# A change to a kernel

A Trainium2 kernel in raw Bass. Each change is traced through the code before it is run; then its result is given, and at the end why.

## The inputs

The reference program's inputs, by name, type and shape:

~~~text
x: float32 [2, 2048, 640]
ctx_2048: float32 [2, 154, 1024]
fside_Bx4x4_0: float32 [2, 4, 4]
L0_xattn_w_q: float32 [640, 640]
L0_xattn_w_k: float32 [1024, 640]
L0_xattn_w_v: float32 [1024, 640]
L0_xattn_w_k_ip: float32 [1024, 640]
L0_xattn_w_v_ip: float32 [1024, 640]
L0_xattn_w_out: float32 [640, 640]
L0_xattn_b_out: float32 [640]
~~~

## The kernel

This version passes the check below. Parts that the changes do not touch are left out, as marked.

~~~python
from contextlib import ExitStack
import numpy as np
import concourse.bass as bass
from concourse import mybir
F32 = mybir.dt.float32
F32R = mybir.dt.float32r
BF16 = mybir.dt.bfloat16
ALU = mybir.AluOpType
ACT = mybir.ActivationFunctionType
AX_X = mybir.AxisListType.X
P = 128
BATCHES, SEQ, D = 2, 2048, 640
CTX, CTX_D = 154, 1024
HEADS, DH = 20, 32
IP = 8
DUMMIES = 4
TEXT = CTX - IP
REM = TEXT - P
TAIL = REM + IP
NEG = -10000.0
SCALE = float(np.float32(1.0) / np.sqrt(np.float32(DH)))
KC = D // P
CC = CTX_D // P
GROUPS = HEADS // 4
QB = 256
QT = QB // P
BLOCKS = BATCHES * SEQ // QB
PER_BATCH = BLOCKS // BATCHES
VW = DH + 1
HALF = D // 2
ROW_MASK, ROW_MAX = 96, 104
STACK = 120
GRID_W, GRID_H = 64, 32
SET_A, SET_B = (0, 1, 2), (3, 4)
FRONT, BACK, NEXT = "front", "back", "next"
STEPS = [
    (BACK, "AUX", 0), (BACK, "S", 3, 0), (FRONT, "Q", 0), (BACK, "S", 3, 1), (FRONT, "Q", 1), (BACK, "S", 4, 0),
    (FRONT, "Q", 2), (BACK, "S", 4, 1), (FRONT, "Q", 3), (BACK, "ST", 0, 0), (BACK, "ST", 0, 1), (BACK, "AUX", 1),
# ... lines 39 to 42 left out
    (BACK, "ST", 4, 0), (BACK, "ST", 4, 1), (BACK, "PV", 3, 0), (BACK, "ST", 4, 2), (BACK, "PV", 3, 1),
    (NEXT, "X", 0), (BACK, "PV", 4, 0), (BACK, "PV", 4, 1), (FRONT, "S", 0, 0), (NEXT, "X", 1), (FRONT, "S", 0, 1),
    (BACK, "AT", 0), (FRONT, "S", 1, 0), (BACK, "AT", 1), (BACK, "O", 0, 0), (FRONT, "S", 1, 1), (NEXT, "X", 2),
    (BACK, "O", 0, 1), (FRONT, "S", 2, 0), (BACK, "O", 1, 0), (FRONT, "S", 2, 1), (BACK, "O", 1, 1),
]
# ... lines 48 to 53 stand in the diff
    return sum(table.get(s[1], 0) for s in STEPS if s[0] == stage)
GEN_F, GEN_B, GEN_N = (uses(stage, GENERAL) for stage in (FRONT, BACK, NEXT))
SC_F, SC_B = uses(FRONT, SCORES), uses(BACK, SCORES)
GEN_ALL = GEN_F + GEN_B + GEN_N
class Iteration:
    def __init__(self, t, stages, front_batch, back_batch):
        self.t, self.stages = t, stages
        self.front, self.back, self.next = (stage in stages for stage in (FRONT, BACK, NEXT))
        self.batch = {FRONT: front_batch, BACK: back_batch, NEXT: None}
# ... lines 63 to 89 left out
def attention_kernel(nc, x, ctx, boxes, wq, wk, wv, wk_ip, wv_ip, wo, b_out,
                     c_ident, c_grid, c_rows, c_ones, c_pick, out):
    x_rows = x.rearrange("b s d -> (b s) d")
    out_rows = out.rearrange("b s d -> (b s) d")
    mask_dram = nc.dram_tensor("mask_scratch", (IP, BATCHES * SEQ), F32, kind="Internal").ap()
    with ExitStack() as stack:
        def sb(name, shape, dt=F32, where=stack):
            return where.enter_context(nc.sbuf_tensor(name, shape, dt))
# ... lines 98 to 151 stand in the diff
        gen_freed = sem("general_bank_freed")
        q_ready, qh_done = sem("q_product"), sem("q_hi_ready")
        stack_in = [sem("stack_a_in"), sem("stack_b_in")]
        s_ready, s_freed = sem("scores_ready"), sem("maxima_taken")
        split_hi, split_done = sem("max_hi_ready"), [sem("max_a_split"), sem("max_b_split")]
        aux_ready, aux_in = sem("maxima_transposed"), [sem("aux_a_in"), sem("aux_b_in")]
        st_ready, exp_done = sem("scores_t_ready"), sem("exp_done")
        pv_ready, recip_done, norm_done, att_done = sem("pv_ready"), sem("recip_done"), sem("normalised"), sem("attn_ready")
        at_ready, ah_done, al_done = sem("attn_transposed"), sem("at_hi_ready"), sem("at_lo_ready")
        o_ready, out_done = sem("out_product"), sem("out_ready")
        stored = sem("dram_stored")
        xr_loaded, xr_ready = sem("x_res_loaded"), sem("x_res_biased")
# ... lines 164 to 222 stand in the diff
                    if it.back:
                        sp.wait_ge(gen_freed, it.gen_after("AUX", n))
                        for i, g in enumerate(groups):
                            src = aux_rows[n][16 * i:16 * (i + 1), :].bitcast(F32).unsqueeze(1).to_broadcast([16, 4, QB])
                            sp.dma_start(q_stack[ROW_MAX:STACK, 4 * g:4 * g + 4, :].bitcast(F32), src
                                         ).then_inc(aux_in[n], 16)
                    if n == 0 and it.next:
                        sp.wait_ge(xt_ready, t * NX + NX)
                        sp.dma_start(x_in[:], x_rows[bass.ds(t * QB + QB, QB), :].rearrange("(a p) d -> p a d", p=P)
                                     ).then_inc(x_loaded, 16)
                if it.back:
# ... lines 234 to 239 stand in the diff
                        sp.wait_ge(gen_freed, it.gen_after("Q", g1 - 1))
                        if it.back:
                            sp.wait_ge(st_ready, 15 * t - 15 + 3 * g1)
                        for row, part in STACK_PARTS:
                            src = q_hi if part == "hi" else q_lo
                            for j in range(4):
                                sp.dma_start(q_stack[row:row + DH, 4 * g0 + j:4 * g1:4, :].bitcast(F32),
                                             src[DH * j:DH * (j + 1), g0:g1, :].bitcast(F32)).then_inc(stack_in[n], 16)
# ... lines 248 to 253 stand in the diff
                        sp.dma_start(out_rows[bass.ds(t * QB - QB + qt * P, P), :], out_sb[:, qt, :]).then_inc(stored, 16)
            iterations(sp, body)
            sp.wait_ge(stored, 16 * (BATCHES + QT * BLOCKS))
        @block.gpsimd
        def _(pool):
            nc.gpsimd.memset(max_parts[0][:].bitcast(mybir.dt.uint32), 0).then_inc(s_fill, 1)
# ... lines 260 to 266 stand in the diff
                for stage, kind, args, gen, sc in it.steps():
                    if kind == "PV":
                        g, qt = args
                        if (g, qt) == (3, 0):
                            pool.wait_ge(xr_loaded, t * 16)
                            nc.gpsimd.tensor_tensor(x_res[:], x_res[:], bias[:].unsqueeze(1).to_broadcast([P, QT, D]),
                                                    ALU.add).then_inc(xr_ready, 1)
                        pool.wait_ge(norm_done, t * 10 - 10 + 2 * g + qt + 1)
                        nc.gpsimd.tensor_tensor(attn[:, qt, P * g:P * (g + 1)].rearrange("p (h d) -> p h d", d=DH),
                                                o_both[:, qt, 0:4, :], o_both[:, qt, 4:8, :], ALU.add
                                                ).then_inc(att_done, 1)
            iterations(pool, body)
        @block.scalar
# ... lines 280 to 310 stand in the diff
                nc.scalar.activation(xt_hi[:, c0:c1, :].rearrange("p c q -> p (c q)"), ps[:, 0:(c1 - c0) * QB], ACT.Copy
                                     ).then_inc(xh_done, 1)
            for u in range(NX):
# ... lines 314 to 321 stand in the diff
                        x_high(args[0], t * NX + NX + args[0] + 1, bank_a)
                    if kind == "Q":
                        g = args[0]
                        n = 0 if g in SET_A else 1
                        act.wait_ge(q_ready, t * GROUPS + g + 1)
                        if it.back:
                            act.wait_ge(stack_in[n], t * (16 * N_STACK_DMAS))
                        nc.scalar.activation(q_hi[:, g, :], bank_a[:, 0:QB], ACT.Copy).then_inc(qh_done, 1)
                    if kind == "ST":
                        g, u = args
                        act.wait_ge(st_ready, t * 15 - 15 + 3 * g + u + 1)
                        src = scores_t[(3 * g + u) % 2]
                        if u < 2:
                            dst = p_main[:, g % 2, 2 * u:2 * u + 2, :].rearrange("p h q -> p (h q)")
                            nc.scalar.activation(dst, src[:], ACT.Exp).then_inc(exp_done, 1)
                        else:
                            nc.scalar.activation(p_tail[:, g % 2, :], src[:, 0:QB], ACT.Exp).then_inc(exp_done, 1)
                    if kind == "AT":
                        qt = args[0]
# ... lines 341 to 346 stand in the diff
            box, xs, ys = small[0:8, 0:4], small[0:8, 8:8 + GRID_W], small[0:8, 8 + GRID_W:8 + GRID_W + GRID_H]
# ... lines 348 to 354 stand in the diff
            nc.vector.scalar_tensor_tensor(out=gx, in0=xs, scalar=box[:, 2:3], in1=gx, op0=ALU.is_le, op1=ALU.mult)
            nc.vector.scalar_tensor_tensor(out=gy, in0=ys, scalar=box[:, 3:4], in1=gy, op0=ALU.is_le, op1=ALU.mult
                                           ).then_inc(s_msk, 1)
            dve.wait_ge(s_msk, 2)
# ... lines 359 to 364 stand in the diff
                    dve.wait_ge(s_ctx_tr, u + 1)
                    nc.vector.tensor_copy(ctx_t[:, 4 * half:4 * half + 4, b * TEXT:b * TEXT + P],
                                          bank[u][:].rearrange("p (c k) -> p c k", c=4)).then_inc(s_ctx_t, 1)
            dve.wait_ge(s_ctx_tr, 5)
            rest = bank[4][:, 0:CC * BATCHES * TAIL].rearrange("p (c k) -> p c k", c=CC)
            nc.vector.tensor_copy(rest_t[:], rest)
# ... lines 371 to 390 stand in the diff
                    for b in range(BATCHES):
                        w = (c1 - c0) // BATCHES
                        last = nc.vector.scalar_tensor_tensor(
# ... lines 394 to 410 stand in the diff
                nc.vector.tensor_tensor(xt_lo[:, c0:c1, :].rearrange("p c q -> p (c q)"), ps[:, 0:(c1 - c0) * QB],
                                        xt_hi[:, c0:c1, :].bitcast(F32).rearrange("p c q -> p (c q)"),
                                        ALU.subtract).then_inc(gen_freed, 1)
            for u in range(NX):
# ... lines 415 to 420 stand in the diff
                        x_low(args[0], t * NX + NX + args[0] + 1, bank_a)
                    if kind == "Q":
                        g = args[0]
                        dve.wait_ge(qh_done, t * GROUPS + g + 1)
                        nc.vector.tensor_tensor(q_lo[:, g, :], bank_a[:, 0:QB], q_hi[:, g, :].bitcast(F32),
                                                ALU.subtract).then_inc(gen_freed, 1)
                    if kind == "S":
                        g, qt = args
                        for pair in range(2):
                            dve.wait_ge(s_ready, it.sc0 + sc + pair + 1)
                            src = scores[(sc + pair) % 2][:, 0:2 * CTX].rearrange("p (h k) -> p h k", h=2)
                            dst = neg_max[:, qt, g, 4 * pair:4 * pair + 4].rearrange("p (h s) -> p h s", s=2)
                            nc.vector.tensor_reduce(dst[:, :, 0], src[:, :, 0:TEXT], AX_X, ALU.max, negate=True)
                            nc.vector.tensor_reduce(dst[:, :, 1], src[:, :, TEXT:CTX], AX_X, ALU.max, negate=True
                                                    ).then_inc(s_freed, 1)
                        for n, groups in enumerate((SET_A, SET_B)):
                            if (g, qt) == (groups[-1], QT - 1):
                                c0, c1 = 8 * groups[0], 8 * (groups[-1] + 1)
                                parts = max_parts[n][:, :, 0:2 * (c1 - c0)].rearrange("p a (m e) -> p a m e", e=2)
                                whole = neg_max[:].rearrange("p a g e -> p a (g e)")[:, :, c0:c1]
                                dve.wait_ge(s_freed, it.sc0 + sc + 2)
                                nc.vector.tensor_copy(parts[:, :, :, 0], whole).then_inc(split_hi, 1)
                                dve.wait_ge(split_hi, t * 2 + (1 if n == 0 else 0))
                                nc.vector.tensor_tensor(parts[:, :, :, 1], whole, parts[:, :, :, 0].bitcast(F32),
                                                        ALU.subtract).then_inc(split_done[n], 1)
# ... lines 446 to 450 left out
                    if kind == "PV":
# ... lines 452 to 454 left out
                        both = product[qt][:, 0:8 * VW].rearrange("p (e d) -> p e d", d=VW)
                        nc.vector.reciprocal(inv_den[:, qt, :], both[:, :, DH]).then_inc(recip_done, 1)
# ... lines 457 to 459 left out
                        nc.vector.tensor_tensor(o_both[:, qt, :, :], both[:, :, 0:DH],
                                                inv_den[:, qt, :].unsqueeze(2).to_broadcast([P, 8, DH]), ALU.mult
                                                ).then_inc(norm_done, 1)
                    if kind == "AT":
                        qt = args[0]
                        for u, (c0, c1) in enumerate(AT_CHUNKS):
                            dve.wait_ge(ah_done, t * 4 - 4 + 2 * qt + u + 1)
                            nc.vector.tensor_tensor(at_lo[:, qt, P * c0:P * c1], scores_t[u][:, 0:P * (c1 - c0)],
                                                    at_hi[:, qt, P * c0:P * c1].bitcast(F32), ALU.subtract
                                                    ).then_inc(al_done, 1)
                    if kind == "O":
                        qt, half = args
                        if (qt, half) == (0, 0):
                            dve.wait_ge(xr_ready, t + 0)
                        dve.wait_ge(o_ready, t * 4 - 4 + 2 * qt + half + 1)
# ... lines 475 to 480 stand in the diff
            pe.wait_ge(s_ident, 16)
            pe.wait_ge(s_ctx, 16 * 5)
            for b in range(BATCHES):
                for half in range(2):
                    for c in range(4):
                        last = nc.tensor.transpose(bank[2 * b + half][:, P * c:P * (c + 1)],
                                                   ctx_main[:, b, P * (4 * half + c):P * (4 * half + c + 1)], ident[:])
                    last.then_inc(s_ctx_tr, 1)
            n = BATCHES * TAIL
# ... lines 490 to 532 stand in the diff
                    for qt in range(QT):
                        at = (c - c0) * QB + qt * P
                        last = nc.tensor.transpose(ps[:, at:at + P], x_in[:, qt, P * c:P * (c + 1)], ident[:])
                last.then_inc(xt_ready, 1)
            pe.wait_ge(x_loaded, 16)
# ... lines 538 to 541 left out
            def free_general(it, gen):
                pe.wait_ge(gen_freed, it.gen0 + gen - 1)
            def split_product(ps, lhs_hi, lhs_lo, rhs_hi, rhs_lo):
                terms = [(l, r, c) for c in range(KC) for l, r in ((lhs_hi, rhs_hi), (lhs_lo, rhs_hi), (lhs_hi, rhs_lo))]
                for i, (l, r, c) in enumerate(terms):
                    last = nc.tensor.matmul(ps, l(c), r(c), start=(i == 0), stop=(i == len(terms) - 1))
# ... lines 548 to 554 stand in the diff
                        if args[0] == 0:
                            pe.wait_ge(x_loaded, t * 16 + 32)
                        free_general(it, gen)
                        transpose_x(args[0], bank_a)
                    if kind == "Q":
                        g = args[0]
                        if g == 0:
                            pe.wait_ge(gen_freed, it.gen0 + 0)
                        free_general(it, gen)
                        cols = slice(P * g, P * (g + 1))
                        split_product(bank_a[:, 0:QB],
                                      lambda c: wq_hi[:, c, cols], lambda c: wq_lo[:, c, cols],
                                      lambda c: xt_hi[:, c, :], lambda c: xt_lo[:, c, :]).then_inc(q_ready, 1)
                    if kind == "S":
# ... lines 569 to 573 left out
                        for pair in range(2):
                            if it.back or sc + pair >= 2:
                                pe.wait_ge(s_freed, it.sc0 + sc + pair - 1)
                            for i in range(2):
                                h = 4 * g + 2 * pair + i
                                last = nc.tensor.matmul(scores[(sc + pair) % 2][:, i * CTX:(i + 1) * CTX],
                                                        q_stack[0:ROW_MAX, h, P * qt:P * (qt + 1)],
                                                        k_stack[batch][0:ROW_MAX, h, :], start=True, stop=True)
                            last.then_inc(s_ready, 1)
                    if kind == "AUX":
# ... lines 584 to 586 left out
                        for qt in range(QT):
                            last = nc.tensor.transpose(bank_a[0:max_cols[n], P * qt:P * (qt + 1)],
                                                       max_parts[n][:, qt, :].bitcast(F32), ident[:])
                        last.then_inc(aux_ready, 1)
                    if kind == "ST":
# ... lines 592 to 597 left out
                        ps = scores_t[(3 * g + u) % 2]
                        if u < 2:
                            for i in range(2):
                                h = 4 * g + 2 * u + i
                                last = nc.tensor.matmul(ps[:, QB * i:QB * (i + 1)], k_stack[batch][0:STACK, h, 0:P],
                                                        q_stack[0:STACK, h, :], start=True, stop=True)
                        else:
                            for i in range(4):
                                h = 4 * g + i
                                last = nc.tensor.matmul(ps[:, 0:QB], k_tail[batch][0:STACK, h, :],
                                                        q_stack[0:STACK, h, :], start=(i == 0), stop=(i == 3))
                        last.then_inc(st_ready, 1)
                    if kind == "PV":
# ... lines 611 to 618 left out
                        for j in range(4):
                            last = nc.tensor.matmul(product[qt][:, VW * j:VW * (j + 1)], p_main[:, g % 2, j, queries],
                                                    v_main[batch][:, 4 * g + j, :], start=False, stop=(j == 3))
                        last.then_inc(pv_ready, 1)
                    if kind == "AT":
                        qt = args[0]
                        pe.wait_ge(att_done, t * 10 - 1 + qt)
                        for u, (c0, c1) in enumerate(AT_CHUNKS):
                            if qt > 0:
                                pe.wait_ge(al_done, t * 4 - 4 + 2 * qt + u - 1)
                            for c in range(c0, c1):
                                last = nc.tensor.transpose(scores_t[u][:, P * (c - c0):P * (c - c0 + 1)],
                                                           attn[:, qt, P * c:P * (c + 1)], ident[:])
                            last.then_inc(at_ready, 1)
                    if kind == "O":
                        qt, half = args
                        if half == 0:
                            pe.wait_ge(al_done, t * 4 - 4 + 2 * qt + 2)
                        if qt > 0:
                            pe.wait_ge(out_done, t * 4 - 4 + 2 * qt + half - 1)
                        cols = slice(HALF * half, HALF * (half + 1))
# ... lines 640 to 645 stand in the diff
def shape_constants():
    grid = np.zeros((8, GRID_W + GRID_H), np.float32)
    grid[:, :GRID_W] = np.linspace(0.0, 1.0, GRID_W, dtype=np.float32)
    grid[:, GRID_W:] = np.linspace(0.0, 1.0, GRID_H, dtype=np.float32)
    rows = np.zeros((STACK - ROW_MASK, 4, CTX), np.float32)
    for r in range(IP):
        rows[r, :, TEXT + r] = 1.0
    for j in range(4):
        rows[IP + 4 * j:IP + 4 * j + 2, j, :TEXT] = 1.0
        rows[IP + 4 * j + 2:IP + 4 * j + 4, j, TEXT:] = 1.0
    ones = np.zeros((P, 8, VW), np.float32)
    for j in range(4):
        ones[32 * j:32 * j + REM, j, DH] = 1.0
        ones[32 * j + REM:32 * j + TAIL, 4 + j, DH] = 1.0
    pick = np.zeros((9, BATCHES, IP), np.float32)
# ... lines 661 to 667 left out
def kernel(**inputs):
# ... lines 669 to 673 left out
    args = [nc.dram_tensor(name, a.shape, mybir.dt.from_np(a.dtype), kind="ExternalInput").ap()
# ... lines 675 to 679 left out
~~~

## The check

Each version is built for the chip and then run in the instruction-level simulator with its race detector on. The run must end, and the outputs must be finite and agree with the reference within bounds. A version can fail by a data race, a semaphore race, a deadlock, NaN or inf, wrong values, a read of memory that it has not written, or a refusal by the build. The simulator fills memory that was never written with NaN and refuses most reads of bytes that still belong to an earlier tile. The race detector takes semaphore waits and drains, with what follows from them, as order. Queue order serves between TensorE's matmuls and transposes, except in the row-tile case below; on another engine it does not order a compute instruction's write after an earlier compute instruction's read, whatever the distance. It also counts as data races, when nothing orders them, two engines on one PSUM bank and 32-partition quadrant, reads included; two matmuls from different row tiles of one tiling mode into one bank and quadrant; and two Pool instructions in which different Q7 cores both read or both write the same 16 partitions, the cores being counted from each operand's start partition. A wait on an engine's compute instruction covers its earlier compute instructions. Most reads of SBUF or PSUM bytes last written under another tensor's name are refused, padding included.

## Change 1, to the kernel above

~~~diff
--- before.py
+++ after.py
@@ -48,6 +48,9 @@
 X_CHUNKS = ((0, 2), (2, 4), (4, 5))
 NX = len(X_CHUNKS)
 AT_CHUNKS = ((0, 4), (4, 5))
+V_UNITS = [(keys, c0, c1) for keys in ("ip", "batch 0", "rest", "batch 1") for c0, c1 in ((0, 512), (512, D))]
+V_PLACES = {("X", 0): (0, 1), ("S", 1, 0): (2, 3), ("S", 2, 0): (4, 5), None: (6, 7)}
+COUNTS = {1: (0, 3), 2: (3, 6), 3: (6, 8)}
 GENERAL = {"X": 1, "AUX": 1, "Q": 1}
 SCORES = {"S": 2}
 def uses(stage, table):
@@ -98,54 +101,63 @@
         def sem(name):
             return stack.enter_context(nc.semaphore(name))
         ident = sb("ident", [P, P])
-        wq_hi, wq_lo = sb("wq_hi", [P, KC, D], F32R), sb("wq_lo", [P, KC, D], F32R)
-        wo_hi, wo_lo = sb("wo_hi", [P, KC, D], F32R), sb("wo_lo", [P, KC, D], F32R)
+        with ExitStack() as setup:
+            wq_raw, wo_raw = sb("wq_raw", [P, KC, D], where=setup), sb("wo_raw", [P, 2 * KC, D], where=setup)
+        wq_lo = sb("wq_lo", [P, KC, D], F32R)
+        wo_both = sb("wo_both", [P, 2 * KC, D], F32R)
+        wo_hi, wo_lo = wo_both[:, 0:KC, :], wo_both[:, KC:2 * KC, :]
+        wq_hi = sb("wq_hi", [P, KC, D], F32R)
         k_stack = [sb(f"k_stack{b}", [P, HEADS, CTX], F32R) for b in range(BATCHES)]
         k_tail = [sb(f"k_tail{b}", [P, HEADS, P], F32R) for b in range(BATCHES)]
         v_main = [sb(f"v_main{b}", [P, HEADS, VW]) for b in range(BATCHES)]
         v_tail = [sb(f"v_tail{b}", [P, GROUPS, 8 * VW]) for b in range(BATCHES)]
         max_cols = [80, 16 * len(SET_B)]
         max_parts = [sb("max_parts_a", [P, QT, max_cols[0]], F32R), sb("max_parts_b", [P, QT, max_cols[1]], F32R)]
+        neg_max = sb("neg_max", [P, QT, GROUPS, 8])
+        x_in = sb("x_in", [P, QT, D])
         with ExitStack() as setup:
-            w_a, w_b = sb("w_a", [P, CC, D], where=setup), sb("w_b", [P, CC, D], where=setup)
             ctx_main = sb("ctx_main", [P, BATCHES, CTX_D], where=setup)
             ctx_rest = sb("ctx_rest", [P, CTX_D], where=setup)
+            mask = sb("mask", [IP, SEQ], where=setup)
+            w_k_ip = sb("w_k_ip", [P, CC, D], where=setup)
+            w_kv = sb("w_kv", [P, CC, D], where=setup)
             ctx_t = sb("ctx_t", [P, CC, BATCHES * CTX], where=setup)
             rest_t = sb("rest_t", [P, CC, BATCHES * TAIL], where=setup)
-            w_raw = sb("w_raw", [P, KC, D], where=setup)
-            k_hi = sb("k_hi", [P, GROUPS, BATCHES, CTX], F32R, setup)
-            k_lo = sb("k_lo", [P, GROUPS, BATCHES, CTX], F32R, setup)
-            row_consts = sb("row_consts", [P, 4 * CTX], where=setup)
-            inside = sb("inside", [16, SEQ], BF16, setup)
             small = sb("small", [16, 256], where=setup)
             pick = sb("pick", [16, BATCHES * IP], BF16, setup)
-        v_rest = ctx_main[0:BATCHES * REM, 0, 0:D]
-        v_rest_ip = ctx_main[0:BATCHES * IP, 1, 0:D]
-        mask = w_raw[0:IP, :, :].rearrange("p a b -> p (a b)")[:, 0:SEQ]
-        x_in = sb("x_in", [P, QT, D])
-        x_res = sb("x_res", [P, QT, D])
-        bias = sb("bias", [P, D])
+            with ExitStack() as first:
+                row_raw = sb("row_raw", [STACK - ROW_MASK, 4 * CTX], where=first)
+                row_consts = sb("row_consts", [STACK - ROW_MASK, 4 * CTX], F32R, first)
+            v_rest = sb("v_rest", [BATCHES * REM, D], where=setup)
+            v_rest_ip = sb("v_rest_ip", [BATCHES * IP, D], where=setup)
+        w_v_ip = wo_raw[:, 0:CC, :]
+        inside = wo_raw[0:9, CC:2 * KC, :].bitcast(BF16).rearrange("p a b -> p (a b)")[:, 0:SEQ]
+        k_hi, k_lo = (k_tail[i][:].rearrange("p h k -> p (h k)")[:, 0:GROUPS * BATCHES * CTX]
+                      .rearrange("p (g b k) -> p g b k", g=GROUPS, b=BATCHES) for i in range(2))
         xt_hi, xt_lo = sb("xt_hi", [P, KC, QB], F32R), sb("xt_lo", [P, KC, QB], F32R)
         q_hi, q_lo = sb("q_hi", [P, GROUPS, QB], F32R), sb("q_lo", [P, GROUPS, QB], F32R)
         q_stack = sb("q_stack", [P, HEADS, QB], F32R)
-        neg_max = sb("neg_max", [P, QT, GROUPS, 8])
         aux_rows = [sb("aux_a", [16 * len(SET_A), QB], F32R), sb("aux_b", [16 * len(SET_B), QB], F32R)]
         p_main = sb("p_main", [P, 2, 4, QB])
         p_tail = sb("p_tail", [P, 2, QB])
         inv_den = sb("inv_den", [P, QT, 8])
         o_both = sb("o_both", [P, QT, 8, DH])
         attn = sb("attn", [P, QT, D])
+        bias = sb("bias", [P, D])
+        x_res = sb("x_res", [P, QT, D])
         at_hi, at_lo = sb("at_hi", [P, QT, D], F32R), sb("at_lo", [P, QT, D], F32R)
         out_sb = sb("out_sb", [P, QT, D])
         bank = [stack.enter_context(nc.psum_tensor(f"bank{i}", [P, 512], F32)) for i in range(8)]
         general, scores, scores_t, product = bank[0:2], bank[2:4], bank[4:6], bank[6:8]
-        s_ident, s_ctx, s_grid, s_rows = sem("ident_in"), sem("ctx_in"), sem("grid_in"), sem("rows_in")
-        s_wk, s_wv, s_wq, s_wo, s_ones = sem("wk_in"), sem("wv_in"), sem("wq_in"), sem("wo_in"), sem("ones_in")
-        s_bias = sem("bias_in")
+        s_ident, s_ctx, s_grid, s_rows = sem("ident_in"), sem("ctx_in"), sem("grid_in"), sem("stack_rows_in")
+        s_row_raw, s_row_consts = sem("row_consts_in"), sem("row_consts_ready")
+        s_wk = [sem(f"wk_in{g}") for g in range(GROUPS)]
+        s_wv, s_wv_ip, s_wq, s_wo = sem("wv_in"), sem("wv_ip_in"), sem("wq_in"), sem("wo_in")
+        s_ones, s_bias, s_fill, s_ktail_zero = sem("ones_in"), sem("bias_in"), sem("filled"), sem("k_tail_zero")
         s_ctx_tr, s_ctx_t = sem("ctx_transposed"), sem("ctx_t_ready")
-        s_kp, s_khi, s_klo, s_kst = sem("k_product"), sem("k_hi_ready"), sem("k_lo_ready"), sem("k_stack_in")
-        s_vp, s_vc, s_vt = sem("v_product"), sem("v_copied"), sem("v_tail_in")
-        s_fill, s_rowc, s_ktail = sem("filled"), sem("row_consts_copied"), sem("k_tail_ready")
+        s_kp, s_khi, s_klo = sem("k_product"), sem("k_hi_ready"), sem("k_lo_ready")
+        s_kst = [sem(f"k_stack{b}_in") for b in range(BATCHES)]
+        s_vp, s_vc, s_vt, s_ktail = sem("v_product"), sem("v_copied"), sem("v_tail_in"), sem("k_tail_ready")
         s_wsplit_hi, s_wsplit = sem("w_hi_ready"), sem("w_lo_ready")
         s_msk, s_cnt, s_mval = sem("mask_chain"), sem("mask_counts"), sem("mask_values")
         x_loaded, xt_ready, xh_done = sem("x_loaded"), sem("x_transposed"), sem("xt_hi_ready")
@@ -164,59 +176,67 @@
         STACK_PARTS = ((0, "hi"), (32, "lo"), (64, "hi"))
         K_PARTS = ((0, k_hi), (32, k_hi), (64, k_lo))
         N_STACK_DMAS = 4 * len(STACK_PARTS) + 1
-        PRE_CTX = 5
-        V_UNITS = [(b, c0, c1) for b in range(BATCHES) for c0, c1 in ((0, 512), (512, D))]
-        VR_UNITS = [(ip, c0, c1) for ip in (0, 1) for c0, c1 in ((0, 512), (512, D))]
+        def k_bank(g):
+            return bank[5 + g % 3]
+        def v_bank(n):
+            return bank[4 + n % 4]
+        def column_group(w, g):
+            return w.rearrange("(c p) n -> p c n", p=P)[:, :, P * g:P * (g + 1)]
         block = stack.enter_context(nc.Block())
         @block.sync
         def _(sp):
             sp.dma_start(ctx_main[:], ctx[:, 0:P, :].rearrange("b p c -> p b c")).then_inc(s_ctx, 16)
+            sp.dma_start(ident[:], c_ident).then_inc(s_ident, 16)
             for b in range(BATCHES):
                 sp.dma_start(ctx_rest[REM * b:REM * (b + 1), :], ctx[b, P:TEXT, :]).then_inc(s_ctx, 16)
                 o = BATCHES * REM + IP * b
                 sp.dma_start(ctx_rest[o:o + IP, :], ctx[b, TEXT:CTX, :]).then_inc(s_ctx, 16)
-            sp.dma_start(ident[:], c_ident).then_inc(s_ident, 16)
-            sp.dma_start(w_a[:], wk.rearrange("(c p) n -> p c n", p=P)).then_inc(s_wk, 16)
-            sp.dma_start(w_b[:], wk_ip.rearrange("(c p) n -> p c n", p=P)).then_inc(s_wk, 16)
-            sp.dma_start(row_consts[ROW_MASK:STACK, :], c_rows).then_inc(s_rows, 16)
             sp.dma_start(small[0:8, 0:4], boxes.rearrange("b m c -> (b m) c")).then_inc(s_grid, 16)
             sp.dma_start(small[0:8, 8:8 + GRID_W + GRID_H], c_grid).then_inc(s_grid, 16)
             sp.dma_start(small[0:9, 128:128 + BATCHES * IP], c_pick).then_inc(s_grid, 16)
+            sp.dma_start(row_raw[:], c_rows).then_inc(s_row_raw, 16)
+            for g in range(GROUPS):
+                cols = slice(P * g, P * (g + 1))
+                sp.dma_start(w_kv[:, :, cols], column_group(wk, g)).then_inc(s_wk[g], 16)
+                sp.dma_start(w_k_ip[:, :, cols], column_group(wk_ip, g)).then_inc(s_wk[g], 16)
+            sp.dma_start(wq_raw[:], wq.rearrange("(c p) n -> p c n", p=P)).then_inc(s_wq, 16)
+            sp.dma_start(x_in[:], x_rows[0:QB, :].rearrange("(a p) d -> p a d", p=P)).then_inc(x_loaded, 16)
+            sp.dma_start(w_v_ip, wv_ip.rearrange("(c p) n -> p c n", p=P)).then_inc(s_wv_ip, 16)
+            sp.wait_ge(s_row_consts, 1)
             for b in range(BATCHES):
-                for g in range(GROUPS):
-                    sp.dma_start(v_tail[b][:, g, :], c_ones).then_inc(s_ones, 16)
-            for b in range(BATCHES):
-                sp.wait_ge(s_mval, 4 * (b + 1))
-                sp.dma_start(mask_dram[:, b * SEQ:(b + 1) * SEQ], mask).then_inc(stored, 16)
-            sp.wait_ge(stored, 16 * BATCHES)
-            sp.dma_start(w_raw[:], wq.rearrange("(c p) n -> p c n", p=P)).then_inc(s_wq, 16)
-            sp.wait_ge(s_kp, GROUPS)
-            sp.dma_start(w_a[:], wv.rearrange("(c p) n -> p c n", p=P)).then_inc(s_wv, 16)
-            sp.dma_start(w_b[:], wv_ip.rearrange("(c p) n -> p c n", p=P)).then_inc(s_wv, 16)
-            sp.wait_ge(s_wsplit, 1)
-            sp.dma_start(w_raw[:], wo.rearrange("(c p) n -> p c n", p=P)).then_inc(s_wo, 16)
-            sp.wait_ge(s_klo, 2 * GROUPS)
-            for b in range(BATCHES):
+                sp.dma_start(k_stack[b][ROW_MASK:STACK, :, :].bitcast(F32).rearrange("p (g j) k -> p g (j k)", j=4),
+                             row_consts[:].bitcast(F32).unsqueeze(1).to_broadcast([STACK - ROW_MASK, GROUPS, 4 * CTX])
+                             ).then_inc(s_rows, 16)
+                sp.dma_start(v_tail[b][:], c_ones.unsqueeze(1).to_broadcast([P, GROUPS, 8 * VW])).then_inc(s_ones, 16)
+            for g in range(GROUPS):
+                sp.wait_ge(s_kp, g + 1)
+                sp.dma_start(w_kv[:, :, P * g:P * (g + 1)], column_group(wv, g)).then_inc(s_wv, 16)
+                if g in (2, 3):
+                    b = g - 2
+                    sp.wait_ge(s_mval, 4 * (b + 1))
+                    sp.dma_start(mask_dram[:, b * SEQ:(b + 1) * SEQ], mask[:]).then_inc(stored, 16)
+            def keys_to_stack(b):
                 for row, src in K_PARTS:
                     for j in range(4):
                         sp.dma_start(k_stack[b][row:row + DH, j:HEADS:4, :].bitcast(F32),
-                                     src[DH * j:DH * (j + 1), :, b, :].bitcast(F32)).then_inc(s_kst, 16)
-            sp.wait_ge(s_ones, 16 * BATCHES * GROUPS)
-            sp.wait_ge(s_vc, len(V_UNITS) + len(VR_UNITS))
-            for b in range(BATCHES):
-                for j in range(4):
-                    r = 32 * j
-                    sp.dma_start(v_tail[b][r:r + REM, :, VW * j:VW * j + DH],
-                                 v_rest[REM * b:REM * (b + 1), :].rearrange("p (g j d) -> p g j d", j=4, d=DH)[:, :, j, :]
-                                 ).then_inc(s_vt, 16)
-                    sp.dma_start(v_tail[b][r + REM:r + TAIL, :, VW * (4 + j):VW * (4 + j) + DH],
-                                 v_rest_ip[IP * b:IP * (b + 1), :].rearrange("p (g j d) -> p g j d", j=4, d=DH)[:, :, j, :]
-                                 ).then_inc(s_vt, 16)
-            sp.wait_ge(s_vt, 16 * BATCHES * 8)
-            sp.wait_ge(s_ktail, BATCHES * 4)
-            sp.wait_ge(s_wsplit, 2)
-            sp.dma_start(bias[:], b_out.rearrange("(a n) -> a n", a=1).to_broadcast([P, D])).then_inc(s_bias, 16)
-            sp.dma_start(x_in[:], x_rows[0:QB, :].rearrange("(a p) d -> p a d", p=P)).then_inc(x_loaded, 16)
+                                     src[DH * j:DH * (j + 1), :, b, :].bitcast(F32)).then_inc(s_kst[b], 16)
+            def rest_of_setup():
+                keys_to_stack(1)
+                sp.wait_ge(s_vp, 2)
+                sp.dma_start(wo_raw[:, KC:2 * KC, :], wo.rearrange("(c p) n -> p c n", p=P)).then_inc(s_wo, 16)
+                sp.wait_ge(s_ones, 16 * BATCHES)
+                sp.wait_ge(s_vc, 6)
+                for b in range(BATCHES):
+                    for j in range(4):
+                        r = 32 * j
+                        sp.dma_start(v_tail[b][r:r + REM, :, VW * j:VW * j + DH],
+                                     v_rest[REM * b:REM * (b + 1), :].rearrange("p (g j d) -> p g j d", j=4, d=DH)[:, :, j, :]
+                                     ).then_inc(s_vt, 16)
+                        sp.dma_start(v_tail[b][r + REM:r + TAIL, :, VW * (4 + j):VW * (4 + j) + DH],
+                                     v_rest_ip[IP * b:IP * (b + 1), :].rearrange("p (g j d) -> p g j d", j=4, d=DH)[:, :, j, :]
+                                     ).then_inc(s_vt, 16)
+                sp.wait_ge(s_vp, len(V_UNITS))
+                sp.dma_start(bias[:], b_out.rearrange("(a n) -> a n", a=1).to_broadcast([P, D])).then_inc(s_bias, 16)
             def body(it):
                 t = it.t
                 for n, groups in enumerate((SET_A, SET_B)):
@@ -234,6 +254,9 @@
                     sp.wait_ge(stored, t * 16 * QT)
                     sp.dma_start(x_res[:], x_rows[bass.ds(t * QB - QB, QB), :].rearrange("(a p) d -> p a d", p=P)
                                  ).then_inc(xr_loaded, 16)
+                if not it.back:
+                    sp.wait_ge(s_klo, 2 * GROUPS)
+                    keys_to_stack(0)
                 for n, groups in enumerate((SET_A, SET_B)):
                     g0, g1 = groups[0], groups[-1] + 1
                     if it.front:
@@ -248,6 +271,8 @@
                         src = mask_dram[:, bass.ds(t * QB, QB)].unsqueeze(1).to_broadcast([IP, 4 * len(groups), QB])
                         sp.dma_start(q_stack[ROW_MASK:ROW_MAX, 4 * g0:4 * g1, :].bitcast(F32), src
                                      ).then_inc(stack_in[n], 16)
+                if not it.back:
+                    rest_of_setup()
                 if it.back:
                     for qt in range(QT):
                         sp.wait_ge(out_done, t * 4 - 4 + 2 * qt + 2)
@@ -260,7 +285,9 @@
             for b in range(BATCHES):
                 nc.gpsimd.memset(v_main[b][:], 1.0).then_inc(s_fill, 1)
             for b in range(BATCHES):
-                nc.gpsimd.memset(k_tail[b][:].bitcast(mybir.dt.uint32), 0).then_inc(s_fill, 1)
+                pool.wait_ge(s_kst[b], 16 * 12)
+            for b in range(BATCHES):
+                nc.gpsimd.memset(k_tail[b][:].bitcast(mybir.dt.uint32), 0).then_inc(s_ktail_zero, 1)
             pool.wait_ge(s_bias, 16)
             def body(it):
                 t = it.t
@@ -280,31 +307,28 @@
         def _(act):
             for g in range(GROUPS):
                 act.wait_ge(s_kp, g + 1)
-                ps = bank[(PRE_CTX + g) % 8]
+                ps = k_bank(g)
                 nc.scalar.activation(k_hi[:, g, :, 0:TEXT],
                                      ps[:, 0:BATCHES * TEXT].rearrange("p (b k) -> p b k", b=BATCHES),
                                      ACT.Copy, scale=SCALE).then_inc(s_khi, 1)
                 nc.scalar.activation(k_hi[:, g, :, TEXT:CTX],
                                      ps[:, BATCHES * TEXT:BATCHES * CTX].rearrange("p (b k) -> p b k", b=BATCHES),
                                      ACT.Copy, scale=SCALE).then_inc(s_khi, 1)
-                if g == 0:
+                if g == 2:
                     act.wait_ge(s_wq, 16)
-                    nc.scalar.activation(wq_hi[:], w_raw[:], ACT.Copy).then_inc(s_wsplit_hi, 1)
-            act.wait_ge(s_fill, 1 + BATCHES)
-            for n, (b, c0, c1) in enumerate(V_UNITS):
-                act.wait_ge(s_vp, n + 1)
-                h0, h1 = c0 // DH, c1 // DH
-                nc.scalar.activation(v_main[b][:, h0:h1, 0:DH],
-                                     bank[(PRE_CTX + GROUPS + n) % 8][:, 0:c1 - c0].rearrange("p (h d) -> p h d", d=DH),
-                                     ACT.Copy).then_inc(s_vc, 1)
-            for n, (ip, c0, c1) in enumerate(VR_UNITS):
-                act.wait_ge(s_vp, len(V_UNITS) + n + 1)
-                rows = BATCHES * (IP if ip else REM)
-                nc.scalar.activation((v_rest_ip if ip else v_rest)[:, c0:c1],
-                                     bank[(PRE_CTX + GROUPS + len(V_UNITS) + n) % 8][0:rows, 0:c1 - c0],
-                                     ACT.Copy).then_inc(s_vc, 1)
-            act.wait_ge(s_wo, 16)
-            nc.scalar.activation(wo_hi[:], w_raw[:], ACT.Copy).then_inc(s_wsplit_hi, 1)
+                    nc.scalar.activation(wq_hi[:], wq_raw[:], ACT.Copy).then_inc(s_wsplit_hi, 1)
+            def copy_values(units):
+                for n in units:
+                    keys, c0, c1 = V_UNITS[n]
+                    act.wait_ge(s_vp, n + 1)
+                    src = v_bank(n)[:, 0:c1 - c0]
+                    if keys in ("ip", "rest"):
+                        dst = v_rest_ip if keys == "ip" else v_rest
+                        nc.scalar.activation(dst[:, c0:c1], src[0:dst.shape[0], :], ACT.Copy).then_inc(s_vc, 1)
+                    else:
+                        b = 0 if keys == "batch 0" else 1
+                        nc.scalar.activation(v_main[b][:, c0 // DH:c1 // DH, 0:DH], src.rearrange("p (h d) -> p h d", d=DH),
+                                             ACT.Copy).then_inc(s_vc, 1)
             def x_high(u, count, ps):
                 c0, c1 = X_CHUNKS[u]
                 act.wait_ge(xt_ready, count)
@@ -314,8 +338,14 @@
                 x_high(u, u + 1, general[u % 2])
             def body(it):
                 t = it.t
+                if not it.back:
+                    act.wait_ge(s_fill, 1 + BATCHES)
+                    act.wait_ge(stored, 16 * BATCHES)
+                    act.wait_ge(s_rows, 16 * BATCHES)
                 for stage, kind, args, gen, sc in it.steps():
                     bank_a = general[(it.parity + gen) % 2]
+                    if not it.back:
+                        copy_values(V_PLACES.get((kind, *args), ()))
                     if kind == "X":
                         if args[0] == 0:
                             act.wait_ge(q_ready, t * GROUPS + GROUPS)
@@ -341,6 +371,10 @@
                         for u, (c0, c1) in enumerate(AT_CHUNKS):
                             act.wait_ge(at_ready, t * 4 - 4 + 2 * qt + u + 1)
                             nc.scalar.activation(at_hi[:, qt, P * c0:P * c1], scores_t[u][:, 0:P * (c1 - c0)], ACT.Copy).then_inc(ah_done, 1)
+                if not it.back:
+                    copy_values(V_PLACES[None])
+                    act.wait_ge(s_wo, 16)
+                    nc.scalar.activation(wo_hi, wo_raw[:, KC:2 * KC, :], ACT.Copy).then_inc(s_wsplit_hi, 1)
             iterations(act, body)
         @block.vector
         def _(dve):
@@ -348,7 +382,7 @@
             gx, gy = small[0:8, 144:144 + GRID_W], small[0:8, 208:208 + GRID_H]
             dve.wait_ge(s_grid, 48)
             nc.vector.tensor_copy(pick[0:9, :], small[0:9, 128:128 + BATCHES * IP])
-            nc.vector.memset(inside[0:9, :], 1.0)
+            nc.vector.memset(inside, 1.0)
             nc.vector.tensor_scalar(gx, xs, box[:, 0:1], None, ALU.is_ge)
             nc.vector.tensor_scalar(gy, ys, box[:, 1:2], None, ALU.is_ge).then_inc(s_msk, 1)
             dve.wait_ge(s_msk, 1)
@@ -359,6 +393,8 @@
             nc.vector.tensor_tensor(inside[0:8, :].rearrange("p (y x) -> p y x", x=GRID_W),
                                     gy.unsqueeze(2).to_broadcast([8, GRID_H, GRID_W]),
                                     gx.unsqueeze(1).to_broadcast([8, GRID_H, GRID_W]), ALU.mult).then_inc(s_msk, 1)
+            dve.wait_ge(s_row_raw, 16)
+            nc.vector.tensor_copy(row_consts[:], row_raw[:]).then_inc(s_row_consts, 1)
             for b in range(BATCHES):
                 for half in range(2):
                     u = 2 * b + half
@@ -371,20 +407,16 @@
             for b in range(BATCHES):
                 nc.vector.tensor_copy(ctx_t[:, :, b * TEXT + P:(b + 1) * TEXT], rest[:, :, b * REM:(b + 1) * REM])
             nc.vector.tensor_copy(ctx_t[:, :, BATCHES * TEXT:], rest[:, :, BATCHES * REM:]).then_inc(s_ctx_t, 1)
-            for n in range(2 * 4):
-                b, c = n // 4, n % 4
-                dve.wait_ge(s_cnt, n + 1)
-                if n == 4:
-                    dve.wait_ge(stored, 16)
-                nc.vector.tensor_scalar(mask[:, 512 * c:512 * (c + 1)], bank[n % 2][0:IP, :], -1.0, -NEG,
-                                        ALU.max, ALU.mult).then_inc(s_mval, 1)
-            dve.wait_ge(s_rows, 16)
-            for b in range(BATCHES):
-                nc.vector.tensor_copy(k_stack[b][ROW_MASK:STACK, :, :].rearrange("p (g j) k -> p g (j k)", j=4),
-                                      row_consts[ROW_MASK:STACK, :].unsqueeze(1).to_broadcast([STACK - ROW_MASK, GROUPS, 4 * CTX])
-                                      ).then_inc(s_rowc, 1)
+            def mask_values(first, end):
+                for n in range(first, end):
+                    dve.wait_ge(s_cnt, n + 1)
+                    if n == 4:
+                        dve.wait_ge(stored, 16)
+                    c = n % 4
+                    nc.vector.tensor_scalar(mask[:, 512 * c:512 * (c + 1)], bank[2 + n % 3][0:IP, :], -1.0, -NEG,
+                                            ALU.max, ALU.mult).then_inc(s_mval, 1)
             for g in range(GROUPS):
-                ps = bank[(PRE_CTX + g) % 8]
+                ps = k_bank(g)
                 dve.wait_ge(s_khi, 2 * g + 2)
                 for u, (c0, c1, k0, k1) in enumerate(((0, BATCHES * TEXT, 0, TEXT),
                                                       (BATCHES * TEXT, BATCHES * CTX, TEXT, CTX))):
@@ -394,17 +426,21 @@
                             out=k_lo[:, g, b, k0:k1], in0=ps[:, c0 + b * w:c0 + (b + 1) * w], scalar=SCALE,
                             in1=k_hi[:, g, b, k0:k1].bitcast(F32), op0=ALU.mult, op1=ALU.subtract)
                     last.then_inc(s_klo, 1)
-            dve.wait_ge(s_wsplit_hi, 1)
-            nc.vector.tensor_tensor(wq_lo[:], w_raw[:], wq_hi[:].bitcast(F32), ALU.subtract).then_inc(s_wsplit, 1)
-            dve.wait_ge(s_fill, 1 + 2 * BATCHES)
-            dve.wait_ge(s_kst, 16 * 24)
-            dve.wait_ge(s_rowc, BATCHES)
-            for b in range(BATCHES):
-                for j in range(4):
-                    nc.vector.tensor_copy(k_tail[b][0:STACK, j:HEADS:4, 32 * j:32 * j + TAIL],
-                                          k_stack[b][0:STACK, j:HEADS:4, P:CTX].bitcast(F32)).then_inc(s_ktail, 1)
-            dve.wait_ge(s_wsplit_hi, 2)
-            nc.vector.tensor_tensor(wo_lo[:], w_raw[:], wo_hi[:].bitcast(F32), ALU.subtract).then_inc(s_wsplit, 1)
+                if g in COUNTS:
+                    mask_values(*COUNTS[g])
+                if g == 2:
+                    dve.wait_ge(s_wsplit_hi, 1)
+                    nc.vector.tensor_tensor(wq_lo[:], wq_raw[:], wq_hi[:].bitcast(F32), ALU.subtract
+                                            ).then_inc(s_wsplit, 1)
+            def rest_of_setup():
+                dve.wait_ge(s_ktail_zero, BATCHES)
+                dve.wait_ge(s_rows, 16 * BATCHES)
+                for b in range(BATCHES):
+                    for j in range(4):
+                        nc.vector.tensor_copy(k_tail[b][0:STACK, j:HEADS:4, 32 * j:32 * j + TAIL],
+                                              k_stack[b][0:STACK, j:HEADS:4, P:CTX].bitcast(F32)).then_inc(s_ktail, 1)
+                dve.wait_ge(s_wsplit_hi, 2)
+                nc.vector.tensor_tensor(wo_lo, wo_raw[:, KC:2 * KC, :], wo_hi.bitcast(F32), ALU.subtract).then_inc(s_wsplit, 1)
             def x_low(u, count, ps):
                 c0, c1 = X_CHUNKS[u]
                 dve.wait_ge(xh_done, count)
@@ -415,6 +451,8 @@
                 x_low(u, u + 1, general[u % 2])
             def body(it):
                 t = it.t
+                if not it.back:
+                    dve.wait_ge(s_fill, 1 + BATCHES)
                 for stage, kind, args, gen, sc in it.steps():
                     bank_a = general[(it.parity + gen) % 2]
                     if kind == "X":
@@ -475,6 +513,8 @@
                         cols = slice(HALF * half, HALF * (half + 1))
                         nc.vector.tensor_tensor(out_sb[:, qt, cols], product[half][:, 0:HALF], x_res[:, qt, cols], ALU.add
                                                 ).then_inc(out_done, 1)
+                if not it.back:
+                    rest_of_setup()
             iterations(dve, body)
         @block.tensor
         def _(pe):
@@ -490,43 +530,45 @@
             for c in range(CC):
                 last = nc.tensor.transpose(bank[4][:, n * c:n * (c + 1)], ctx_rest[0:n, P * c:P * (c + 1)], ident[0:n, 0:n])
             last.then_inc(s_ctx_tr, 1)
+            pe.wait_ge(s_ctx_t, 5)
             pe.wait_ge(s_msk, 3)
-            pe.wait_ge(s_ctx_t, 5)
-            for n in range(2 * 4):
-                b, c = n // 4, n % 4
-                if n >= 2:
-                    pe.wait_ge(s_mval, n - 1)
-                nc.tensor.matmul(bank[n % 2][0:IP, :], pick[0:9, IP * b:IP * (b + 1)], inside[0:9, 512 * c:512 * (c + 1)],
-                                 start=True, stop=True).then_inc(s_cnt, 1)
-            pe.wait_ge(s_wk, 32)
-            pe.wait_ge(s_mval, 8)
             text, both = BATCHES * TEXT, BATCHES * CTX
             for g in range(GROUPS):
-                ps = bank[(PRE_CTX + g) % 8]
+                pe.wait_ge(s_wk[g], 32)
+                if g >= 3:
+                    pe.wait_ge(s_klo, 2 * (g - 2))
+                ps = k_bank(g)
                 for c in range(CC):
-                    nc.tensor.matmul(ps[:, 0:text], w_a[:, c, P * g:P * (g + 1)], ctx_t[:, c, 0:text],
+                    nc.tensor.matmul(ps[:, 0:text], w_kv[:, c, P * g:P * (g + 1)], ctx_t[:, c, 0:text],
                                      start=(c == 0), stop=(c == CC - 1))
                 for c in range(CC):
-                    last = nc.tensor.matmul(ps[:, text:both], w_b[:, c, P * g:P * (g + 1)], ctx_t[:, c, text:both],
+                    last = nc.tensor.matmul(ps[:, text:both], w_k_ip[:, c, P * g:P * (g + 1)], ctx_t[:, c, text:both],
                                             start=(c == 0), stop=(c == CC - 1))
                 last.then_inc(s_kp, 1)
-            pe.wait_ge(s_wv, 32)
-            for n, (b, c0, c1) in enumerate(V_UNITS):
-                if n + GROUPS >= 8:
-                    pe.wait_ge(s_klo, 2 * (n + GROUPS - 7))
-                for c in range(CC):
-                    last = nc.tensor.matmul(bank[(PRE_CTX + GROUPS + n) % 8][:, 0:c1 - c0],
-                                            ctx_t[:, c, b * TEXT:b * TEXT + P], w_a[:, c, c0:c1],
-                                            start=(c == 0), stop=(c == CC - 1))
-                last.then_inc(s_vp, 1)
-            for n, (ip, c0, c1) in enumerate(VR_UNITS):
-                pe.wait_ge(s_klo, 2 * min(GROUPS, n + len(V_UNITS) + GROUPS - 7))
-                r0, r1 = (BATCHES * REM, BATCHES * TAIL) if ip else (0, BATCHES * REM)
-                for c in range(CC):
-                    last = nc.tensor.matmul(bank[(PRE_CTX + GROUPS + len(V_UNITS) + n) % 8][0:r1 - r0, 0:c1 - c0],
-                                            rest_t[:, c, r0:r1], (w_b if ip else w_a)[:, c, c0:c1],
-                                            start=(c == 0), stop=(c == CC - 1))
-                last.then_inc(s_vp, 1)
+                for n in range(*COUNTS.get(g, (0, 0))):
+                    b, c = n // 4, n % 4
+                    if n >= 3:
+                        pe.wait_ge(s_mval, n - 2)
+                    nc.tensor.matmul(bank[2 + n % 3][0:IP, :], pick[0:9, IP * b:IP * (b + 1)],
+                                     inside[:, 512 * c:512 * (c + 1)], start=True, stop=True).then_inc(s_cnt, 1)
+            def make_values(units):
+                for n in units:
+                    keys, c0, c1 = V_UNITS[n]
+                    if n == 0:
+                        pe.wait_ge(s_klo, 2 * GROUPS)
+                        pe.wait_ge(s_mval, 2 * 4)
+                        pe.wait_ge(s_wv_ip, 16)
+                    if n == 2:
+                        pe.wait_ge(s_wv, 16 * GROUPS)
+                    if n >= 4:
+                        pe.wait_ge(s_vc, n - 3)
+                    rows = {"ip": rest_t[:, :, BATCHES * REM:], "rest": rest_t[:, :, 0:BATCHES * REM],
+                            "batch 0": ctx_t[:, :, 0:P], "batch 1": ctx_t[:, :, TEXT:TEXT + P]}[keys]
+                    for c in range(CC):
+                        last = nc.tensor.matmul(v_bank(n)[0:rows.shape[2], 0:c1 - c0], rows[:, c, :],
+                                                (w_v_ip if keys == "ip" else w_kv)[:, c, c0:c1],
+                                                start=(c == 0), stop=(c == CC - 1))
+                    last.then_inc(s_vp, 1)
             def transpose_x(u, ps):
                 c0, c1 = X_CHUNKS[u]
                 for c in range(c0, c1):
@@ -548,7 +590,14 @@
                 return last
             def body(it):
                 t = it.t
+                if not it.back:
+                    pe.wait_ge(s_wsplit, 1)
                 for stage, kind, args, gen, sc in it.steps():
+                    if not it.back:
+                        make_values(V_PLACES.get((kind, *args), ()))
+                        if (kind, *args) == ("S", 0, 0):
+                            pe.wait_ge(s_kst[0], 16 * 12)
+                            pe.wait_ge(s_rows, 16 * BATCHES)
                     batch = it.batch[stage]
                     bank_a = general[(it.parity + gen) % 2]
                     if kind == "X":
@@ -640,6 +689,12 @@
                         split_product(product[half][:, 0:HALF],
                                       lambda c: at_hi[:, qt, P * c:P * (c + 1)], lambda c: at_lo[:, qt, P * c:P * (c + 1)],
                                       lambda c: wo_hi[:, c, cols], lambda c: wo_lo[:, c, cols]).then_inc(o_ready, 1)
+                if not it.back:
+                    make_values(V_PLACES[None])
+                    pe.wait_ge(s_vc, len(V_UNITS))
+                    pe.wait_ge(s_ktail, 4 * BATCHES)
+                    pe.wait_ge(s_vt, 16 * 8 * BATCHES)
+                    pe.wait_ge(s_wsplit, 2)
             iterations(pe, body)
 _INS = ["x", "ctx_2048", "fside_Bx4x4_0", "L0_xattn_w_q", "L0_xattn_w_k", "L0_xattn_w_v",
         "L0_xattn_w_k_ip", "L0_xattn_w_v_ip", "L0_xattn_w_out", "L0_xattn_b_out"]
~~~

### Trace

1. The diff, hunk by hunk.
- Constants: `V_UNITS` (8 units), `V_PLACES`, `COUNTS`.
- Allocation: `wq_raw` and `wo_raw` sit in a scope that closes at once, followed by `wq_lo`, `wo_both`, `wq_hi`. `w_v_ip` and `inside` become views of `wo_raw`. `k_hi` and `k_lo` become views of `k_tail`. `row_raw` and `row_consts` sit in an inner scope, followed by `v_rest` and `v_rest_ip`. New semaphores are added.
- Sync: K banks are 5+g%3 and V banks 4+n%4. Loads are reordered, and `w_kv` is reloaded with wv per group. `keys_to_stack` and `rest_of_setup` move into trip 0.
- Pool: the `k_tail` memset comes after `s_kst`.
- Scalar: `copy_values` and the `wo_hi` copy run in trip 0.
- Vector: the `row_consts` copy is added, `mask_values` uses banks 2..4, and `rest_of_setup` is added.
- Tensor: count matmuls are interleaved with the K groups, `make_values` is added, and trip 0 closes with four waits.

2. Addresses per partition, with a closed scope's space reused. One [P,KC,D] fp32 block is 5·640·4 = 12800 B. Counted from the end of `ident`:
- `wq_raw` is 0..12800 and `wo_raw` is 12800..38400.
- `wq_lo` is 0..12800, over `wq_raw`.
- `wo_both` is 12800..38400, over `wo_raw`. `wo_hi` covers slots 0..4 and `wo_lo` covers slots 5..9.
- `wq_hi` is fresh space.

Is a byte read under the wrong name? `wq_hi` reads `wq_raw` after `s_wq`. `wq_lo` reads `wq_raw` in place after `s_wsplit_hi` 1, and `wq_raw` is not read afterwards. wo is loaded into `wo_raw[:, KC:2*KC]`, copied to `wo_hi`, and `wo_lo` is written in place. Each read finds the name that last wrote the bytes.

3. Overwrites inside `wo_raw`. `w_v_ip` is slots 0..7. `inside` is slots 8..9, 5120 B, of which 4096 B are used, so the two are disjoint. The wo load over slots 5..9 waits for `s_vp` 2. Units 0 and 1 are the only readers of `w_v_ip`. The count matmuls reading `inside` are earlier TensorE instructions, so that wait covers them. The `wo_hi` write over slots 0..4 follows `s_wo` and `s_vp` 8. Ordered.

4. Space. The persistent part in bytes:
- `ident` 512
- weights 51200
- `k_stack` 24640
- `k_tail` 20480
- `v_main` 5280
- `v_tail` 10560
- `max_parts` 896
- `neg_max` 320
- `x_in` 5120
- total 119008

Setup offsets from that base B:
- `ctx_main` 0..8192
- `ctx_rest` ..12288
- `mask` ..20480
- `w_k_ip` ..40960
- `w_kv` ..61440
- `ctx_t` ..71296
- `rest_t` ..72960
- `small` ..73984
- `pick` ..74016
- `row_raw` ..76480 and `row_consts` ..78944
- `v_rest` 74016..76576 and `v_rest_ip` ..79136

The setup peak is 198144. Main tensors from B:
- `xt_hi` 0..5120 and `xt_lo` ..10240
- `q_hi` ..15360 and `q_lo` ..20480
- `q_stack` ..40960
- aux ..43008
- `p_main` ..51200 and `p_tail` ..53248
- `inv_den` ..53312
- `o_both` ..55360
- `attn` ..60480
- `bias` ..63040
- `x_res` ..68160
- `at_hi` ..73280 and `at_lo` ..78400
- `out_sb` ..83520

The main peak is 202528, against about 208 KiB = 212992. It fits.

5. Overlays, one by one.
- `xt_*` over `ctx_main` and `ctx_rest`: the first `x_high` follows ScalarE's wait for `s_kp` 5, which covers the ctx transposes.
- `q_hi` over the tail of `ctx_rest` and the start of `mask`: ScalarE waits for `stored` 32, so both mask stores have finished.
- `q_lo` over `mask`: it waits on `qh_done`, which follows that wait.
- `q_stack` exactly over `w_k_ip`: sync waits for `s_klo` 10, which follows from `s_kp` 5.
- aux through `out_sb`: these are written from trip 1 onward, and TensorE ends trip 0 waiting for `s_vc` 8, `s_ktail` 8, `s_vt` 256 and `s_wsplit` 2.
- `bias` over the tail of `w_kv` and the start of `ctx_t`: the load waits for `s_vp` 8.
- `x_res` over `ctx_t`: it is loaded by sync after the same wait.
- `at_lo` over `v_rest`: the v_tail DMAs finish by `s_vt` 256.

No overlay is left open here.

6. `v_rest` and `v_rest_ip` over the row constants. The first write is `copy_values((0,1))`, after `act.wait_ge(s_rows, 32)`. That wait covers the DMAs reading `row_consts`, which followed `s_row_consts`. Closed.

7. PSUM in setup. K groups use banks 5, 6, 7, 5, 6. Group 3 waits for `s_klo` 2 and group 4 for `s_klo` 4, which frees banks 5 and 6. VectorE reads after `s_khi` 2g+2, so it never shares a bank with ScalarE.

Counts n = 0..7 use banks 2, 3, 4, 2, 3, 4, 2, 3. The first three follow `s_ctx_t` 5. Count n ≥ 3 waits for `s_mval` n−2, which is the read of count n−3. The x prologue uses banks 0 and 1, freed by `s_ctx_t` 5.

V unit 0 waits for `s_klo` 10 and `s_mval` 8. Unit n ≥ 4 waits for `s_vc` n−3. The S matmuls on banks 2 and 3 follow unit 0's wait, since ("X",0) precedes ("S",0,0). No conflict.

8. Deadlock in setup? The chain of waits runs as follows.
- VectorE at n=4 waits for `stored` 16.
- Sync issues that store at g=2, after `s_kp` 3 and `s_mval` 4.
- Value 4 needs count 3, which needs `s_mval` 1, done at g=1.
- Count 7 needs `s_mval` 5, which the store releases.
- The second store needs `s_kp` 4 and `s_mval` 8, and neither depends on later sync work.

In trip 0, sync waits for `s_vc` 6 only after issuing the stack DMAs and `keys_to_stack(1)`. ScalarE issues units 4 and 5 at ("S",2,0). VectorE's tail needs Pool's memsets, which need `s_kst` 192 each. No cycle appears.

9. Shared DMA semaphores. `s_wk[g]` 32, `s_wv` 80, `s_rows` 32, `s_ones` 32, `s_kst` 192 and `s_vt` 256 are all full counts. The wait `stored` 16 competes with the second store, which needs `s_mval` 8 and so lies behind it. `x_loaded` 16 precedes the second load through `xt_ready`. These waits are unambiguous.

10. Is the mask in DRAM complete before sync reads it? The old `sp.wait_ge(stored, 16 * BATCHES)` is removed. The read in trip 0 follows `sp.wait_ge(gen_freed, it.gen_after("Q", g1 - 1))`. That increment is `q_lo`, which follows `qh_done`, which follows ScalarE's `stored` 32. The order is carried transitively.

11. `k_hi` and `k_lo` in `k_tail`. Each uses 1540 of 2560 elements. `keys_to_stack(0)` and `keys_to_stack(1)` follow `s_klo` 10. Pool zeroes the tensors only after both `s_kst` counts, and VectorE refills them after `s_ktail_zero` 2. `w_kv` group g is overwritten after `s_kp` g+1. All ordered.

12. Operands. The `v_tail` broadcast load is an fp32 copy whose source repeats. The row DMA is bitcast to F32 on both sides, so no cast is needed. The `inside` view starts 4-byte aligned. The `row_consts` copy starts at partition 0. The lhsT widths of the setup matmuls are 8, 16, 36 and 128. The x prologue and the iteration driver are left out.

13. Weighing. No fault was found in the printed lines. The riskiest accesses are two: the `q_stack` and `q_hi` writes over live setup space, and the mask read from DRAM. The first is closed by `sp.wait_ge(s_klo, 2 * GROUPS)` and the second by `act.wait_ge(stored, 16 * BATCHES)`. Some risk remains in padding shifts of the overlays and in the in-place splits under aliased names. The forecast is a pass.

Verdict before the run: it passes the check (chance of passing: 62 in 100).

### Result

The version passed the check.

## Why change 1 passed

A near version read memory that it had not written, or went out of bounds:

~~~text
RuntimeError: Attempt to read data for sbuf tensor k_stack0 (id: 14) accessed memory that's potentially conflicting with
  - k_stack_rows0 (line 100, 
~~~

From that version to this one (the hunks that bear on the fault; 2 others are left out):

~~~diff
--- before.py
+++ after.py
@@ -108,6 +108,4 @@
         wo_hi, wo_lo = wo_both[:, 0:KC, :], wo_both[:, KC:2 * KC, :]
         wq_hi = sb("wq_hi", [P, KC, D], F32R)
-        with ExitStack() as setup:
-            k_stack_rows = [sb(f"k_stack_rows{b}", [P, HEADS, CTX], where=setup) for b in range(BATCHES)]
         k_stack = [sb(f"k_stack{b}", [P, HEADS, CTX], F32R) for b in range(BATCHES)]
         k_tail = [sb(f"k_tail{b}", [P, HEADS, P], F32R) for b in range(BATCHES)]
@@ -126,8 +124,11 @@
             ctx_t = sb("ctx_t", [P, CC, BATCHES * CTX], where=setup)
             rest_t = sb("rest_t", [P, CC, BATCHES * TAIL], where=setup)
+            small = sb("small", [16, 256], where=setup)
+            pick = sb("pick", [16, BATCHES * IP], BF16, setup)
+            with ExitStack() as first:
+                row_raw = sb("row_raw", [STACK - ROW_MASK, 4 * CTX], where=first)
+                row_consts = sb("row_consts", [STACK - ROW_MASK, 4 * CTX], F32R, first)
             v_rest = sb("v_rest", [BATCHES * REM, D], where=setup)
             v_rest_ip = sb("v_rest_ip", [BATCHES * IP, D], where=setup)
-            small = sb("small", [16, 256], where=setup)
-            pick = sb("pick", [16, BATCHES * IP], BF16, setup)
         w_v_ip = wo_raw[:, 0:CC, :]
         inside = wo_raw[0:9, CC:2 * KC, :].bitcast(BF16).rearrange("p a b -> p (a b)")[:, 0:SEQ]
@@ -200,7 +203,9 @@
             sp.dma_start(x_in[:], x_rows[0:QB, :].rearrange("(a p) d -> p a d", p=P)).then_inc(x_loaded, 16)
             sp.dma_start(w_v_ip, wv_ip.rearrange("(c p) n -> p c n", p=P)).then_inc(s_wv_ip, 16)
+            sp.wait_ge(s_row_consts, 1)
             for b in range(BATCHES):
-                sp.dma_start(k_stack_rows[b][ROW_MASK:STACK, :, :].rearrange("p (g j) k -> p g (j k)", j=4),
-                             c_rows.unsqueeze(1).to_broadcast([STACK - ROW_MASK, GROUPS, 4 * CTX])).then_inc(s_rows, 16)
+                sp.dma_start(k_stack[b][ROW_MASK:STACK, :, :].bitcast(F32).rearrange("p (g j) k -> p g (j k)", j=4),
+                             row_consts[:].bitcast(F32).unsqueeze(1).to_broadcast([STACK - ROW_MASK, GROUPS, 4 * CTX])
+                             ).then_inc(s_rows, 16)
                 sp.dma_start(v_tail[b][:], c_ones.unsqueeze(1).to_broadcast([P, GROUPS, 8 * VW])).then_inc(s_ones, 16)
             for g in range(GROUPS):
@@ -337,4 +342,5 @@
                     act.wait_ge(s_fill, 1 + BATCHES)
                     act.wait_ge(stored, 16 * BATCHES)
+                    act.wait_ge(s_rows, 16 * BATCHES)
                 for stage, kind, args, gen, sc in it.steps():
                     bank_a = general[(it.parity + gen) % 2]
@@ -388,4 +394,6 @@
                                     gy.unsqueeze(2).to_broadcast([8, GRID_H, GRID_W]),
                                     gx.unsqueeze(1).to_broadcast([8, GRID_H, GRID_W]), ALU.mult).then_inc(s_msk, 1)
+            dve.wait_ge(s_row_raw, 16)
+            nc.vector.tensor_copy(row_consts[:], row_raw[:]).then_inc(s_row_consts, 1)
             for b in range(BATCHES):
                 for half in range(2):
~~~

The rule comes from the check and the near version's message: most reads of SBUF or PSUM bytes last written under another tensor's name are refused.

The exposed place is partitions 96..119 of `k_stack`. The near version freed `k_stack_rows`, allocated `k_stack` on the same bytes, and filled those partitions through `k_stack_rows[b][ROW_MASK:STACK, :, :]`. `keys_to_stack` rewrites only partitions 0..95, so the rest kept the old name, and the message pairs `k_stack0` with `k_stack_rows0`. The printed part of it names no instruction. The likely reader is the first score matmul, whose `k_stack[batch][0:ROW_MAX, h, :]` reaches partitions 96..103.

This version writes `k_stack[b][ROW_MASK:STACK, :, :].bitcast(F32)` from `row_consts`, after `sp.wait_ge(s_row_consts, 1)`. TensorE and VectorE read those rows only after `s_rows` reaches 32.

The weight aliases that stay are rewritten under the new name before they are read: `wq_lo` over `wq_raw` by the in-place subtract, `wo_hi` and `wo_lo` over `wo_raw` by the copy and the subtract.

The staging adds one overlay inside the setup space, `v_rest` and `v_rest_ip` over `row_raw` and `row_consts`. `act.wait_ge(s_rows, 16 * BATCHES)` holds their first write until both row DMAs have finished; a version without that wait is not run. Behaviour on the chip is not run either.

The trace in hindsight. Steps 2, 5 and 6 decided it, through the name check on the weight aliases and the overlay waits. The byte sums recount correctly (119008, 198144, 202528).

Step 5 is false in "aux through `out_sb`: these are written from trip 1 onward": `bias` lies in that range and is loaded in trip 0, after `s_vp` 8, as its next line says.

Step 13 is false where it lets `sp.wait_ge(s_klo, 2 * GROUPS)` close the `q_hi` write as well. That wait holds sync and so the `q_stack` writes; `q_hi` is written by ScalarE and is held over `mask` by `act.wait_ge(stored, 16 * BATCHES)`, as step 5 says.

No step checked under which name `k_stack` partitions 96..119 are written; step 12 looked only at that DMA's dtype.

Steps 5, 7 and 10 rested on left-out lines: the x prologue, `steps()` and `gen_after`. The pass settles step 13's doubts about padding and in-place splits, for the simulator only.

To carry over. When a change lays a tensor over a freed one or reroutes a fill, list for each partition range that is read which instruction last wrote it and under which tensor name. For most reads, an alias passes this check only where every byte read has been rewritten under the reader's name.
